# A change to a kernel

A Trainium2 kernel in Tile for eight cores. Each change is traced through the code before it is run; then its result is given, and at the end why.

## The inputs

From the reference program:

~~~python
kernel_name = 'mk_seq_preln_d1_jaxref_r4_aba6a8'
~~~

The reference program's inputs, by name, type and shape, before any split over the cores:

~~~text
L0_attn_x: bfloat16 [8, 1024, 256]
L0_attn_gamma: bfloat16 [256]
L0_attn_Wq: bfloat16 [256, 1024]
L0_attn_Wkv: bfloat16 [256, 2048]
L0_attn_W_bilinear: bfloat16 [16, 64, 64]
L0_attn_Wo: bfloat16 [1024, 256]
L0_ffn_ln1_g: bfloat16 [256]
L0_ffn_ln1_b: bfloat16 [256]
L0_ffn_w1: bfloat16 [1024, 256]
L0_ffn_b1: bfloat16 [1024]
L0_ffn_ln2_g: bfloat16 [1024]
L0_ffn_ln2_b: bfloat16 [1024]
L0_ffn_w2: bfloat16 [256, 1024]
L0_ffn_b2: bfloat16 [256]
~~~

## The kernel

This version passes the check below. Lines that stand in the diff are not repeated here, as marked.

~~~python
import numpy as np
import concourse.bass as bass
import concourse.tile as tile
from concourse import mybir
FP32 = mybir.dt.float32
FP16 = mybir.dt.float16
BF16 = mybir.dt.bfloat16
ACT = mybir.ActivationFunctionType
ALU = mybir.AluOpType
AX = mybir.AxisListType
N = 1024
DIM = 256
NT = 8
NP = 8
EPS = 1e-5
def input_shard_spec():
    return {"L0_attn_x": (("core_a", "core_b", "hbm"), None, None)}
def _tables():
    d = 64
    theta = (1.0 / np.float32(10000.0) ** (np.arange(0, d, 2, dtype=np.float32) / np.float32(d))).astype(np.float32)
    fr = np.arange(N, dtype=np.float32)[:, None] * theta[None, :]
    emb = np.concatenate([fr, fr], axis=-1).astype(np.float32)
    c, s = np.cos(emb).T, np.sin(emb).T
    idx = np.arange(64)
    sgn = np.where(idx % 2 == 0, -1.0, 1.0)[:, None]
# ... lines 26 to 32 stand in the diff
    nc = tc.nc
    I = {k[3:]: v[tuple(slice(None) for _ in v.shape)] for k, v in ins.items()}
    out = outs[0]
    tab_np, sgn_np = _tables()
    tab_d = nc.inline_tensor(tab_np, name="rope_tab")
    sgn_d = nc.inline_tensor(sgn_np, name="row_sign")
    eye_d = nc.inline_tensor(np.eye(128, dtype=np.float16), name="eye16")
    from contextlib import ExitStack
    with ExitStack() as st:
        cp = st.enter_context(tc.sbuf_pool(name="const", bufs=1))
        wp = st.enter_context(tc.sbuf_pool(name="work", bufs=2))
# ... lines 44 to 53 stand in the diff
        wkv = cp.tile([128, 2, 2048], BF16, name="wkv")
        nc.sync.dma_start(out=wkv[:], in_=I["attn_Wkv"].rearrange("(c p) n -> p c n", p=128))
        nc.scalar.dma_start(out=wq[:], in_=I["attn_Wq"].rearrange("(c p) n -> p c n", p=128))
        ident = cp.tile([128, 128], FP16, name="ident")
        nc.gpsimd.dma_start(out=ident[:], in_=eye_d[:, :])
        vecs = cp.tile([128, 6, 2], BF16, name="vecs")
        nc.gpsimd.dma_start(out=vecs[:, 0, :], in_=I["attn_gamma"].rearrange("(c p) -> p c", p=128), allow_slow_non_contiguous=True)
        tab = cp.tile([128, 3, 1024], FP16, name="tab")
        nc.gpsimd.dma_start(out=tab[:], in_=tab_d[:, :, :])
        sgn = cp.tile([128, 1], FP32, name="sgn")
        nc.gpsimd.dma_start(out=sgn[:], in_=sgn_d[:, :])
        bd = cp.tile([128, NP, 128], BF16, name="bd")
        bdp = cp.tile([128, NP, 128], BF16, name="bdp")
        nc.gpsimd.memset(bd[:], 0.0)
        nc.gpsimd.memset(bdp[:], 0.0)
        W = I["attn_W_bilinear"]
        for par in range(2):
            o = 64 * par
            wv_ = W[par::2].rearrange("q d e -> d q e")
            nc.sync.dma_start(out=bd[o:o + 64, :, o:o + 64], in_=wv_)
            nc.sync.dma_start(out=bdp[o:o + 64:2, :, o:o + 64], in_=wv_[1::2])
            nc.sync.dma_start(out=bdp[o + 1:o + 64:2, :, o:o + 64], in_=wv_[0::2])
        wo = cp.tile([128, 8, DIM], BF16, name="wo")
        nc.sync.dma_start(out=wo[:], in_=I["attn_Wo"].rearrange("(c p) n -> p c n", p=128))
        nc.gpsimd.dma_start(out=vecs[:, 1, :], in_=I["ffn_ln1_g"].rearrange("(c p) -> p c", p=128), allow_slow_non_contiguous=True)
        nc.gpsimd.dma_start(out=vecs[:, 2, :], in_=I["ffn_ln1_b"].rearrange("(c p) -> p c", p=128), allow_slow_non_contiguous=True)
        hv = cp.tile([128, 3, 8], BF16, name="hv")
        nc.gpsimd.dma_start(out=hv[:, 0, :], in_=I["ffn_b1"].rearrange("(c p) -> p c", p=128), allow_slow_non_contiguous=True)
        nc.gpsimd.dma_start(out=hv[:, 1, :], in_=I["ffn_ln2_g"].rearrange("(c p) -> p c", p=128), allow_slow_non_contiguous=True)
# ... lines 83 to 149 stand in the diff
                    for c in range(2):
                        nc.tensor.matmul(ps[:, i, :], xnT[:, c, t * 128:(t + 1) * 128],
# ... lines 152 to 335 stand in the diff
~~~

## The check

Each version is built for the chip and then run in the instruction-level simulator with its race detector on. The run must end, and the outputs must be finite and agree with the reference within bounds. A version can fail by a data race, a semaphore race, a deadlock, NaN or inf, wrong values, a read of memory that it has not written, or a refusal by the build. The simulator fills memory that was never written with NaN and refuses most reads of bytes that still belong to an earlier tile. Tile gives a tile its slot at its first write; tiles of one tag take their slots in the order in which the code first writes them, while other ready work may be reordered; a deadlock over slots is found when the kernel is built.

## Change 1, to the kernel above

~~~diff
--- before.py
+++ after.py
@@ -26,7 +26,8 @@
     cos2 = np.concatenate([c, c], 0)
     sin_signed = np.concatenate([s * sgn] * 2, 0)
     sin_partner = np.concatenate([s[idx ^ 1]] * 2, 0)
-    tab = np.stack([cos2, sin_signed, sin_partner], 1).astype(np.float16)
+    perm = (np.arange(128)[None, :] * 8 + np.arange(8)[:, None]).reshape(-1)
+    tab = np.stack([cos2, sin_signed, sin_partner], 1)[:, :, perm].astype(np.float16)
     col = np.where(np.arange(128) % 2 == 0, 1.0, -1.0).astype(np.float32)[:, None]
     return tab, col
 def kernel(tc, ins, outs):
@@ -44,10 +45,11 @@
         dp = st.enter_context(tc.tile_pool(name="dram", bufs=1, space=bass.MemoryType.DRAM))
         psS = st.enter_context(tc.psum_pool(name="psS", bufs=3))
         psM = st.enter_context(tc.psum_pool(name="psM", bufs=2))
+        held = [0]
         def mtile(shape, dt=FP32):
             return psM.tile(shape, dt, name="m", tag="m")
         x_sb = cp.tile([128, NT, DIM], BF16, name="x_sb")
-        xv = I["attn_x"][0].rearrange("(t p) d -> p t d", p=128)
+        xv = I["attn_x"][0].rearrange("(p t) d -> p t d", p=128)
         nc.sync.dma_start(out=x_sb[:, 0:4], in_=xv[:, 0:4])
         nc.scalar.dma_start(out=x_sb[:, 4:8], in_=xv[:, 4:8])
         wq = cp.tile([128, 2, 1024], BF16, name="wq")
@@ -83,67 +85,80 @@
         nc.gpsimd.dma_start(out=hv[:, 2, :], in_=I["ffn_ln2_b"].rearrange("(c p) -> p c", p=128), allow_slow_non_contiguous=True)
         b2bc = cp.tile([128, DIM], BF16, name="b2bc")
         nc.gpsimd.dma_start(out=b2bc[:], in_=I["ffn_b2"].partition_broadcast(128))
-        vecf = cp.tile([128, 3, 2], FP32, name="vecf")
+        ET = mybir.EngineType
+        st.enter_context(tc.manual_schedule(engines={ET.PE, ET.DVE, ET.Activation, ET.Pool, ET.SP}))
         st6 = cp.tile([128, NT, 6], FP32, name="st6")
         mv = cp.tile([128, NT, 2], FP32, name="mv")
-        rr = cp.tile([128, NT, 3], FP32, name="rr")
+        rr = cp.tile([128, NT], FP32, name="rr")
         xnT = cp.tile([128, 2, N], FP16, name="xnT")
+        xh = cp.tile([128, NT, DIM], FP16, name="xh")
         gam = cp.tile([128, 2], FP32, name="gam")
-        nc.vector.tensor_copy(out=gam[:], in_=vecs[:, 0, :])
-        for t in range(NT):
-            nc.vector.bn_stats(out=st6[:, t, :], in_=x_sb[:, t, :])
-            nc.vector.bn_aggr(out=mv[:, t, :], in_=st6[:, t, :])
         mhalf = cp.tile([128, NT], FP32, name="mhalf")
         nc.gpsimd.memset(mhalf[:], -0.5)
-        def double_rstd(var, r, tmp, n):
-            nc.gpsimd.tensor_scalar(out=tmp, in0=var, scalar1=EPS, scalar2=None, op0=ALU.add)
-            nc.gpsimd.tensor_tensor(out=tmp, in0=tmp, in1=mhalf[:, 0:n], op=ALU.pow)
-            nc.gpsimd.tensor_tensor(out=r, in0=tmp, in1=tmp, op=ALU.mult)
-            nc.gpsimd.tensor_tensor(out=r, in0=r, in1=var, op=ALU.mult)
-            nc.gpsimd.tensor_scalar(out=r, in0=r, scalar1=EPS, scalar2=None, op0=ALU.add)
+        nc.gpsimd.tensor_copy(out=gam[:], in_=vecs[:, 0, :])
+        def double_rstd(r, var, n):
+            nc.gpsimd.tensor_scalar(out=r, in0=var, scalar1=1.0 + EPS, scalar2=EPS * EPS, op0=ALU.mult, op1=ALU.add)
             nc.gpsimd.tensor_tensor(out=r, in0=r, in1=mhalf[:, 0:n], op=ALU.pow)
-            nc.gpsimd.tensor_tensor(out=r, in0=r, in1=tmp, op=ALU.mult)
-        double_rstd(mv[:, :, 1], rr[:, :, 0], rr[:, :, 1], NT)
-        with tc.psum_pool(name="psT", bufs=1) if False else ExitStack():
-            xh = cp.tile([128, NT, DIM], FP16, name="xh")
-            for t in range(NT):
+        for h in range(2):
+            for t in range(4 * h, 4 * h + 4):
+                nc.vector.bn_stats(out=st6[:, t, :], in_=x_sb[:, t, :])
+                nc.vector.bn_aggr(out=mv[:, t, :], in_=st6[:, t, :])
+            double_rstd(rr[:, 4 * h:4 * h + 4], mv[:, 4 * h:4 * h + 4, 1], 4)
+        for h in range(2):
+            for t in range(4 * h, 4 * h + 4):
                 nc.vector.tensor_scalar(out=xh[:, t, :], in0=x_sb[:, t, :], scalar1=mv[:, t, 0:1],
-                                        scalar2=rr[:, t, 0:1], op0=ALU.subtract, op1=ALU.mult)
+                                        scalar2=rr[:, t:t + 1], op0=ALU.subtract, op1=ALU.mult)
             for c in range(2):
-                pt = mtile([128, N], FP16)
-                for t in range(NT):
-                    nc.tensor.transpose(out=pt[:, t * 128:(t + 1) * 128], in_=xh[:, t, c * 128:(c + 1) * 128], identity=ident[:])
+                pt = mtile([128, 512], FP16)
+                for i in range(4):
+                    t = 4 * h + i
+                    nc.tensor.transpose(out=pt[:, i * 128:(i + 1) * 128], in_=xh[:, t, c * 128:(c + 1) * 128], identity=ident[:])
                 if c == 0:
-                    nc.vector.tensor_scalar(out=xnT[:, c, :], in0=pt[:], scalar1=gam[:, c:c + 1], scalar2=None, op0=ALU.mult)
+                    nc.vector.tensor_scalar(out=xnT[:, c, h * 512:(h + 1) * 512], in0=pt[:], scalar1=gam[:, c:c + 1], scalar2=None, op0=ALU.mult)
                 else:
-                    nc.scalar.activation(out=xnT[:, c, :], in_=pt[:], func=ACT.Copy, scale=gam[:, c:c + 1])
-        for q in range(NP):
-            pass
-        nc.gpsimd.tensor_scalar(out=bdp[:], in0=bdp[:], scalar1=sgn[:, 0:1], scalar2=None, op0=ALU.mult)
+                    nc.scalar.activation(out=xnT[:, c, h * 512:(h + 1) * 512], in_=pt[:], func=ACT.Copy, scale=gam[:, c:c + 1])
         kt = cp.tile([128, NP, N], FP16, name="kt")
         va = cp.tile([128, NT, 16, 65], FP16, name="va")
-        nc.gpsimd.memset(va[:, :, :, 64:65], 1.0)
         qz = [cp.tile([128, 2, 512], FP16, name=f"qz{p}") for p in range(NP)]
-        for p in range(NP):
-            nc.gpsimd.memset(qz[p][64:128, 0, :], 0.0)
-            nc.gpsimd.memset(qz[p][0:64, 1, :], 0.0)
-        def proj_kv(p):
+        def pool_head():
+            nc.gpsimd.tensor_scalar(out=bdp[:], in0=bdp[:], scalar1=sgn[:, 0:1], scalar2=None, op0=ALU.mult)
+        def pool_head2():
+            nc.gpsimd.memset(va[:, :, :, 64:65], 1.0)
+            for p in range(NP):
+                nc.gpsimd.memset(qz[p][64:128, 0, :], 0.0)
+                nc.gpsimd.memset(qz[p][0:64, 1, :], 0.0)
+        def g_k(p):
             kraw = wp.tile([128, N], FP16, name="kraw")
             for j in range(2):
+                while held[0]:
+                    yield
                 ps = mtile([128, 512])
                 for c in range(2):
                     nc.tensor.matmul(ps[:], wkv[:, c, p * 128:(p + 1) * 128], xnT[:, c, j * 512:(j + 1) * 512], start=c == 0, stop=c == 1)
                 nc.scalar.copy(out=kraw[:, j * 512:(j + 1) * 512], in_=ps[:])
+                yield
             kc = wp.tile([128, N], FP16, name="kc")
             ks = wp.tile([128, N], FP16, name="ks")
-            nc.gpsimd.tensor_tensor(out=kc[:], in0=kraw[:], in1=tab[:, 0, :], op=ALU.mult)
-            nc.vector.tensor_tensor(out=ks[:], in0=kraw[:], in1=tab[:, 2, :], op=ALU.mult)
             for j in range(2):
+                s = slice(j * 512, (j + 1) * 512)
+                nc.gpsimd.tensor_tensor(out=kc[:, s], in0=kraw[:, s], in1=tab[:, 0, s], op=ALU.mult)
+                e = nc.vector if p == 0 else nc.gpsimd
+                e.tensor_tensor(out=ks[:, s], in0=kraw[:, s], in1=tab[:, 2, s], op=ALU.mult)
+            yield
+            yield
+            yield
+            for j in range(2):
+                while held[0]:
+                    yield
                 ps = mtile([128, 512])
                 nc.tensor.matmul(ps[:], bd[:, p, :], kc[:, j * 512:(j + 1) * 512], start=True, stop=False)
                 nc.tensor.matmul(ps[:], bdp[:, p, :], ks[:, j * 512:(j + 1) * 512], start=False, stop=True)
                 nc.scalar.mul(out=kt[:, p, j * 512:(j + 1) * 512], in_=ps[:], mul=0.125)
+                yield
+        def g_v(p):
             for tb in range(2):
+                while held[0]:
+                    yield
                 ps = mtile([128, 4, 128])
                 for i in range(4):
                     t = tb * 4 + i
@@ -152,184 +167,316 @@
                                          wkv[:, c, 1024 + p * 128:1024 + (p + 1) * 128], start=c == 0, stop=c == 1)
                 nc.scalar.copy(out=va[:, tb * 4:(tb + 1) * 4, 2 * p:2 * p + 2, 0:64],
                                in_=ps[:].rearrange("p i (h d) -> p i h d", h=2))
-        def proj_q(p, half):
+                yield
+        def g_q(p, half):
             o = half * 512
+            while held[0]:
+                yield
             ps = mtile([128, 512])
             for c in range(2):
                 nc.tensor.matmul(ps[:], wq[:, c, p * 128:(p + 1) * 128], xnT[:, c, o:o + 512], start=c == 0, stop=c == 1)
             qraw = wp.tile([128, 512], FP16, name="qraw")
             nc.scalar.copy(out=qraw[:], in_=ps[:])
+            yield
             qsw = wp.tile([128, 512], FP16, name="qsw")
             nc.sync.dma_start(out=qsw[0:128:2, :], in_=qraw[1:128:2, :])
             nc.sync.dma_start(out=qsw[1:128:2, :], in_=qraw[0:128:2, :])
             qa = wp.tile([128, 512], FP16, name="qa")
+            nc.gpsimd.tensor_tensor(out=qa[:], in0=qraw[:], in1=tab[:, 0, o:o + 512], op=ALU.mult)
+            yield
+            yield
             qb = wp.tile([128, 512], FP16, name="qb")
-            nc.gpsimd.tensor_tensor(out=qa[:], in0=qraw[:], in1=tab[:, 0, o:o + 512], op=ALU.mult)
             nc.gpsimd.tensor_tensor(out=qb[:], in0=qsw[:], in1=tab[:, 1, o:o + 512], op=ALU.mult)
+            yield
+            yield
             for par in range(2):
                 s = slice(64 * par, 64 * par + 64)
                 nc.vector.tensor_tensor(out=qz[p][s, par, :], in0=qa[s, :], in1=qb[s, :], op=ALU.add)
-        def unit(p, t, attn):
-            P = wp.tile([128, 2, N], FP16, name="P", bufs=3)
-            tl = t % 4
-            for par in range(2):
-                S = psS.tile([128, N], FP32, name="S", tag="S")
-                for j in range(2):
-                    nc.tensor.matmul(S[:, j * 512:(j + 1) * 512], qz[p][:, par, tl * 128:(tl + 1) * 128],
-                                     kt[:, p, j * 512:(j + 1) * 512], start=True, stop=True)
-                nm = wp.tile([128, 1], FP32, name="nm", bufs=6)
-                nc.vector.tensor_reduce(out=nm[:], in_=S[:], axis=AX.X, op=ALU.max, negate=True)
-                nc.scalar.activation(out=P[:, par, :], in_=S[:], func=ACT.Exp, bias=nm[:, 0:1])
-            PT = wp.tile([128, 16, 128], FP16, name="PT", bufs=3)
-            nc.sync.dma_start_transpose(out=PT[:], in_=P[:].rearrange("p a n -> p (a n)"))
-            O = mtile([128, 2, 65])
-            for par in range(2):
-                for c in range(8):
-                    nc.tensor.matmul(O[:, par, :], PT[:, par * 8 + c, :], va[:, c, 2 * p + par, :], start=c == 0, stop=c == 7)
-            rc = wp.tile([128, 2, 1], FP32, name="rc", bufs=4)
-            nc.vector.reciprocal(out=rc[:], in_=O[:, :, 64:65])
-            nc.vector.tensor_tensor(out=attn[:, p * 128:(p + 1) * 128].rearrange("p (h d) -> p h d", h=2),
-                                    in0=O[:, :, 0:64], in1=rc[:].to_broadcast([128, 2, 64]), op=ALU.mult)
+            yield
         w1q = cp.tile([128, 2, 1024], BF16, name="w1q")
-        gp = cp.tile([128, 8, 258], FP16, name="gp")
+        gp = cp.tile([128, 8, 256], FP16, name="gp")
         b1f = cp.tile([128, 8], FP32, name="b1f")
         g1s = cp.tile([128, 2, 2], FP32, name="g1s")
         dbc = cp.tile([128, DIM], FP32, name="dbc")
         sc = cp.tile([128, 8], FP32, name="sc")
         ones_bf = cp.tile([128, 1], BF16, name="ones_bf")
-        nc.gpsimd.memset(ones_bf[:], 1.0)
-        def ffn_prep():
-            with tc.sbuf_pool(name="prep", bufs=1) as pp:
-                w1t = wp.tile([128, 2, 1024], BF16, name="g", tag="g", bufs=1)
-                w2t = pp.tile([128, 8, DIM], BF16, name="w2t")
-                nc.sync.dma_start_transpose(out=w1t[:], in_=I["ffn_w1"])
-                nc.sync.dma_start_transpose(out=w2t[:], in_=I["ffn_w2"])
-                ab = pp.tile([128, 2], FP32, name="ab")
-                nc.vector.tensor_reduce(out=ab[:, 0:1], in_=w1t[:], axis=AX.XY, op=ALU.add, apply_absolute_value=True)
-                nc.vector.tensor_reduce(out=ab[:, 1:2], in_=w2t[:], axis=AX.XY, op=ALU.add, apply_absolute_value=True)
-                onesf = pp.tile([128, 128], FP32, name="onesf")
-                nc.gpsimd.memset(onesf[:], 1.0)
-                pm = mtile([128, 2])
-                nc.tensor.matmul(pm[:], onesf[:], ab[:], start=True, stop=True)
-                mn = pp.tile([128, 2], FP32, name="mn")
-                nc.vector.tensor_scalar(out=mn[:], in0=pm[:], scalar1=1.0 / (1024 * 256), scalar2=EPS, op0=ALU.mult, op1=ALU.max)
-                nc.vector.reciprocal(out=sc[:, 0:2], in_=mn[:])
-                nc.vector.reciprocal(out=sc[:, 2:4], in_=sc[:, 0:2])
-                neg = wp.tile([128, 8 * DIM], BF16, name="gq", tag="gq", bufs=1)
-                w2q = pp.tile([128, 8, DIM], BF16, name="w2q")
-                for src, dst, k in ((w1t[:].rearrange("p a b -> p (a b)"), w1q[:].rearrange("p a b -> p (a b)"), 0),
-                                    (w2t[:].rearrange("p a b -> p (a b)"), w2q[:].rearrange("p a b -> p (a b)"), 1)):
-                    nc.vector.tensor_scalar(out=neg[:], in0=src, scalar1=sc[:, k:k + 1], scalar2=-0.5, op0=ALU.mult, op1=ALU.is_lt)
-                    nc.vector.tensor_scalar(out=dst, in0=src, scalar1=sc[:, k:k + 1], scalar2=0.5, op0=ALU.mult, op1=ALU.is_gt)
-                    nc.vector.tensor_tensor(out=dst, in0=dst, in1=neg[:], op=ALU.subtract)
-                nc.gpsimd.tensor_copy(out=b1f[:], in_=hv[:, 0, :])
-                nc.gpsimd.tensor_scalar(out=g1s[:, 0, :], in0=vecs[:, 1, :], scalar1=sc[:, 2:3], scalar2=None, op0=ALU.mult)
-                nc.gpsimd.tensor_scalar(out=g1s[:, 1, :], in0=vecs[:, 2, :], scalar1=sc[:, 2:3], scalar2=None, op0=ALU.mult)
-                g2 = pp.tile([128, 8, DIM], FP16, name="g2m")
-                g2f = pp.tile([128, 8, 1], FP32, name="g2f")
-                nc.gpsimd.tensor_copy(out=g2f[:, :, 0], in_=hv[:, 1, :])
-                for c in range(8):
-                    nc.vector.tensor_scalar(out=g2[:, c, :], in0=w2q[:, c, :], scalar1=g2f[:, c, :], scalar2=None, op0=ALU.mult)
-                ones16 = pp.tile([128, 128], FP16, name="ones16")
-                nc.gpsimd.memset(ones16[:], 1.0 / 1024)
-                pc = mtile([128, DIM])
-                for c in range(8):
-                    nc.tensor.matmul(pc[:], ones16[:], g2[:, c, :], start=c == 0, stop=c == 7)
-                csum = pp.tile([128, DIM], FP32, name="csum")
-                nc.vector.tensor_copy(out=csum[:], in_=pc[:])
-                for c in range(8):
-                    nc.vector.tensor_tensor(out=gp[:, c, 0:DIM], in0=g2[:, c, :], in1=csum[:], op=ALU.subtract)
-                nc.gpsimd.memset(gp[:, :, DIM:DIM + 2], 1.0)
-                bb = pp.tile([128, 8, 128], BF16, name="bb")
-                nc.gpsimd.tensor_copy(out=bb[:], in_=hv[:, 2, :].unsqueeze(2).to_broadcast([128, 8, 128]))
-                pd = mtile([128, DIM])
-                for c in range(8):
-                    nc.tensor.matmul(pd[:], bb[:, c, :], w2q[:, c, :], start=c == 0, stop=c == 7)
-                nc.vector.scalar_tensor_tensor(out=dbc[:], in0=pd[:], scalar=sc[:, 3:4], in1=b2bc[:], op0=ALU.mult, op1=ALU.add)
+        ones16c = cp.tile([128, 1], FP16, name="ones16c")
+        onesf = cp.tile([128, 128], FP32, name="onesf")
+        ones16 = cp.tile([128, 128], FP16, name="ones16")
+        ab = cp.tile([128, 2], FP32, name="ab")
+        mn = cp.tile([128, 2], FP32, name="mn")
+        g2f = cp.tile([128, 8, 1], FP32, name="g2f")
+        wt = wp.tile([128, 2, 8, DIM], BF16, name="g", tag="g", bufs=1)
+        wz = wp.tile([128, 2, 8, DIM], BF16, name="gq", tag="gq", bufs=1)
+        w1t = wt[:, 0].rearrange("p a b -> p (a b)")
+        w2t = wt[:, 1].rearrange("p a b -> p (a b)")
+        neg = wz[:, 0].rearrange("p a b -> p (a b)")
+        nc.sync.dma_start_transpose(out=w1t.rearrange("p (a b) -> p a b", a=2), in_=I["ffn_w1"])
+        nc.sync.dma_start_transpose(out=wt[:, 1], in_=I["ffn_w2"])
+        def g_prep():
+            nc.gpsimd.memset(ones_bf[:], 1.0)
+            nc.gpsimd.memset(ones16c[:], 1.0)
+            nc.gpsimd.memset(onesf[:], 1.0)
+            nc.gpsimd.memset(ones16[:], 1.0 / 1024)
+            nc.gpsimd.tensor_copy(out=b1f[:], in_=hv[:, 0, :])
+            nc.gpsimd.tensor_copy(out=g2f[:, :, 0], in_=hv[:, 1, :])
+            bb = wp.tile([128, 8, 128], BF16, name="bb", tag="aT")
+            nc.gpsimd.tensor_copy(out=bb[:], in_=hv[:, 2, :].unsqueeze(2).to_broadcast([128, 8, 128]))
+            for k in range(2):
+                nc.vector.tensor_reduce(out=ab[:, k:k + 1], in_=wt[:, k], axis=AX.XY, op=ALU.add, apply_absolute_value=True)
+            yield
+            while held[0]:
+                yield
+            pm = mtile([128, 2])
+            held[0] = 1
+            nc.tensor.matmul(pm[:], onesf[:], ab[:], start=True, stop=True)
+            yield
+            nc.vector.tensor_scalar(out=mn[:], in0=pm[:], scalar1=1.0 / (1024 * 256), scalar2=EPS, op0=ALU.mult, op1=ALU.max)
+            held[0] = 0
+            nc.vector.reciprocal(out=sc[:, 0:2], in_=mn[:])
+            nc.vector.reciprocal(out=sc[:, 2:4], in_=sc[:, 0:2])
+            yield
+            nc.gpsimd.tensor_scalar(out=g1s[:, 0, :], in0=vecs[:, 1, :], scalar1=sc[:, 2:3], scalar2=None, op0=ALU.mult)
+            nc.gpsimd.tensor_scalar(out=g1s[:, 1, :], in0=vecs[:, 2, :], scalar1=sc[:, 2:3], scalar2=None, op0=ALU.mult)
+            for src, dst, k in ((w2t, wz[:, 1].rearrange("p a b -> p (a b)"), 1),
+                                (w1t, w1q[:].rearrange("p a b -> p (a b)"), 0)):
+                nc.vector.tensor_scalar(out=neg, in0=src, scalar1=sc[:, k:k + 1], scalar2=-0.5, op0=ALU.mult, op1=ALU.is_lt)
+                yield
+                nc.vector.tensor_scalar(out=dst, in0=src, scalar1=sc[:, k:k + 1], scalar2=0.5, op0=ALU.mult, op1=ALU.is_gt)
+                yield
+                nc.vector.tensor_tensor(out=dst, in0=dst, in1=neg, op=ALU.subtract)
+                yield
+            w2q = wz[:, 1]
+            g2 = xh
+            for c in range(8):
+                nc.vector.tensor_scalar(out=g2[:, c, :], in0=w2q[:, c, :], scalar1=g2f[:, c, :], scalar2=None, op0=ALU.mult)
+                if c % 4 == 3:
+                    yield
+            yield
+            while held[0]:
+                yield
+            pc = mtile([128, DIM])
+            held[0] = 1
+            for c in range(8):
+                nc.tensor.matmul(pc[:], ones16[:], g2[:, c, :], start=c == 0, stop=c == 7)
+            yield
+            csum = wp.tile([128, DIM], FP16, name="csum", tag="qraw")
+            nc.vector.tensor_copy(out=csum[:], in_=pc[:])
+            held[0] = 0
+            yield
+            for c in range(8):
+                nc.vector.tensor_tensor(out=gp[:, c, 0:DIM], in0=g2[:, c, :], in1=csum[:], op=ALU.subtract)
+                if c % 2 == 1:
+                    yield
+            while held[0]:
+                yield
+            pd = mtile([128, DIM])
+            held[0] = 1
+            for c in range(8):
+                nc.tensor.matmul(pd[:], bb[:, c, :], w2q[:, c, :], start=c == 0, stop=c == 7)
+            yield
+            nc.vector.scalar_tensor_tensor(out=dbc[:], in0=pd[:], scalar=sc[:, 3:4], in1=b2bc[:], op0=ALU.mult, op1=ALU.add)
+            held[0] = 0
+            yield
         every_d = dp.tile([8, 128, NT, DIM], BF16, name="every")
         obuf = cp.tile([128, NT, DIM], BF16, name="obuf")
         x1d = {}
-        hT = {}
-        def post_attn(t, attn, hslot, hTt):
-            aT = wp.tile([128, 8, 128], FP16, name="aT")
+        def g_post(t, attn, hslot, hTt):
+            aT = wp.tile([128, 8, 128], FP16, name="aT", tag="aT")
             nc.sync.dma_start_transpose(out=aT[:], in_=attn[:])
+            yield
+            yield
+            yield
+            yield
+            while held[0]:
+                yield
             py = mtile([128, DIM])
+            held[0] = 1
             for c in range(8):
                 nc.tensor.matmul(py[:], aT[:, c, :], wo[:, c, :], start=c == 0, stop=c == 7)
+            yield
             x1 = wp.tile([128, DIM], FP32, name="x1")
             nc.vector.tensor_tensor(out=x1[:], in0=py[:], in1=x_sb[:, t, :], op=ALU.add)
+            held[0] = 0
             s6 = wp.tile([128, 6], FP32, name="s6")
             m2 = wp.tile([128, 2], FP32, name="m2")
-            r2 = wp.tile([128, 2], FP32, name="r2")
+            r2 = wp.tile([128, 1], FP32, name="r2")
             nc.vector.bn_stats(out=s6[:], in_=x1[:])
             nc.vector.bn_aggr(out=m2[:], in_=s6[:])
-            double_rstd(m2[:, 1:2], r2[:, 0:1], r2[:, 1:2], 1)
+            double_rstd(r2[:], m2[:, 1:2], 1)
+            yield
             xd = wp.tile([128, DIM], FP32, name="xd", bufs=5)
             nc.gpsimd.tensor_tensor(out=xd[:], in0=x1[:], in1=dbc[:], op=ALU.add)
             x1d[t] = xd
+            yield
             xh1 = wp.tile([128, DIM], FP16, name="xh1")
-            nc.vector.tensor_scalar(out=xh1[:], in0=x1[:], scalar1=m2[:, 0:1], scalar2=r2[:, 0:1], op0=ALU.subtract, op1=ALU.mult)
+            nc.vector.tensor_scalar(out=xh1[:], in0=x1[:], scalar1=m2[:, 0:1], scalar2=r2[:], op0=ALU.subtract, op1=ALU.mult)
+            yield
+            while held[0]:
+                yield
             pt = mtile([128, 2, 128], FP16)
             for c in range(2):
                 nc.tensor.transpose(out=pt[:, c, :], in_=xh1[:, c * 128:(c + 1) * 128], identity=ident[:])
             for c in range(2):
-                nc.vector.tensor_scalar(out=hTt[:, c, hslot * 128:(hslot + 1) * 128], in0=pt[:, c, :], scalar1=g1s[:, 0, c:c + 1],
-                                        scalar2=g1s[:, 1, c:c + 1], op0=ALU.mult, op1=ALU.add)
-        def ffn(tiles, hTt):
+                nc.scalar.activation(out=hTt[:, c, hslot * 128:(hslot + 1) * 128], in_=pt[:, c, :], func=ACT.Identity,
+                                     scale=g1s[:, 0, c:c + 1], bias=g1s[:, 1, c:c + 1])
+            yield
+        def g_ffn(tiles, hTt):
             n = 128 * len(tiles)
             g = wp.tile([128, 8, 512], FP16, name="g", tag="g", bufs=1)
             gq = wp.tile([128, 8, 512], BF16, name="gq", tag="gq", bufs=1)
             for hc in range(8):
+                while held[0]:
+                    yield
                 ph = mtile([128, 512])
                 for c in range(2):
                     nc.tensor.matmul(ph[:, 0:n], w1q[:, c, hc * 128:(hc + 1) * 128], hTt[:, c, 0:n], start=c == 0, stop=c == 1)
                 nc.scalar.activation(out=g[:, hc, 0:n], in_=ph[:, 0:n], func=ACT.Gelu, bias=b1f[:, hc:hc + 1])
                 nc.gpsimd.tensor_tensor(out=gq[:, hc, 0:n], in0=g[:, hc, 0:n], in1=g[:, hc, 0:n], op=ALU.mult)
+            yield
+            yield
+            q = {}
             for i, t in enumerate(tiles):
                 s = slice(i * 128, (i + 1) * 128)
-                po = mtile([128, 258])
+                while held[0]:
+                    yield
+                pq = mtile([128, 2])
+                held[0] = 1
                 for hc in range(8):
-                    nc.tensor.matmul(po[:, 0:257], g[:, hc, s], gp[:, hc, 0:257], start=hc == 0, stop=hc == 7)
+                    nc.tensor.matmul(pq[:, 0:1], g[:, hc, s], ones16c[:], start=hc == 0, stop=hc == 7)
                 for hc in range(8):
-                    nc.tensor.matmul(po[:, 257:258], gq[:, hc, s], ones_bf[:], start=hc == 0, stop=hc == 7)
+                    nc.tensor.matmul(pq[:, 1:2], gq[:, hc, s], ones_bf[:], start=hc == 0, stop=hc == 7)
+                yield
                 q = wp.tile([128, 4], FP32, name="q4")
-                nc.vector.tensor_scalar(out=q[:, 0:2], in0=po[:, 256:258], scalar1=1.0 / 1024, scalar2=None, op0=ALU.mult)
+                nc.vector.tensor_scalar(out=q[:, 0:2], in0=pq[:], scalar1=1.0 / 1024, scalar2=None, op0=ALU.mult)
+                held[0] = 0
                 nc.gpsimd.tensor_tensor(out=q[:, 2:3], in0=q[:, 0:1], in1=q[:, 0:1], op=ALU.mult)
                 nc.gpsimd.tensor_tensor(out=q[:, 1:2], in0=q[:, 1:2], in1=q[:, 2:3], op=ALU.subtract)
                 nc.gpsimd.tensor_scalar(out=q[:, 1:2], in0=q[:, 1:2], scalar1=EPS, scalar2=None, op0=ALU.add)
                 nc.gpsimd.tensor_tensor(out=q[:, 1:2], in0=q[:, 1:2], in1=mhalf[:, 0:1], op=ALU.pow)
                 nc.gpsimd.tensor_tensor(out=q[:, 3:4], in0=q[:, 1:2], in1=sc[:, 3:4], op=ALU.mult)
-                nc.vector.scalar_tensor_tensor(out=obuf[:, t, :], in0=po[:, 0:DIM], scalar=q[:, 3:4], in1=x1d[t][:], op0=ALU.mult, op1=ALU.add)
-        attnA = [cp.tile([128, 1024], FP16, name=f"attnA{t}") for t in range(4)]
-        for p in range(NP):
-            proj_q(p, 0)
-            proj_kv(p)
-            for t in range(4):
-                unit(p, t, attnA[t])
-            if p == 2:
-                ffn_prep()
+                while held[0]:
+                    yield
+                po = mtile([128, 256])
+                held[0] = 1
+                for hc in range(8):
+                    nc.tensor.matmul(po[:], g[:, hc, s], gp[:, hc, :], start=hc == 0, stop=hc == 7)
+                yield
+                nc.vector.scalar_tensor_tensor(out=obuf[:, t, :], in0=po[:], scalar=q[:, 3:4], in1=x1d[t][:], op0=ALU.mult, op1=ALU.add)
+                held[0] = 0
+                yield
+        attn = {t: cp.tile([128, 1024], FP16, name=f"attn{t}") for t in range(6)}
+        attn[6], attn[7] = attn[0], attn[1]
         hA = cp.tile([128, 2, 512], FP16, name="hA")
         hB = cp.tile([128, 2, 512], FP16, name="hB")
+        units = [(p, t) for p in range(NP) for t in range(4)] + [(p, t) for t in range(4, 8) for p in range(NP)]
+        LAG = 3
+        starts = {}
+        def at(slot, gen):
+            starts.setdefault(slot, []).append(gen)
+        gk = {p: g_k(p) for p in range(NP)}
+        gq_ = {(p, h): g_q(p, h) for p in range(NP) for h in range(2)}
+        gv = {p: g_v(p) for p in range(NP)}
         for p in range(NP):
-            proj_q(p, 1)
-        for t in range(4, 8):
-            attnB = wp.tile([128, 1024], FP16, name="attnB")
-            for p in range(NP):
-                unit(p, t, attnB)
-            if t == 4:
-                for u in range(4):
-                    post_attn(u, attnA[u], u, hA)
-            if t == 5:
-                ffn([0, 1, 2, 3], hA)
-            post_attn(t, attnB, t - 4, hB)
-        ffn([4, 5, 6, 7], hB)
+            b = 8 * p
+            at(max(b - 13, 0), gk[p])
+            at(max(b - 10, 0), gq_[p, 0])
+            at(b, gv[p])
+            at(b + 12 if p < 7 else 57, gq_[p, 1])
+        at(10, g_prep())
+        for i in range(4):
+            at(2 * (28 + i + LAG) + 3, g_post(i, attn[i], i, hA))
+        at(86, g_ffn([0, 1, 2, 3], hA))
+        for i in range(4, 8):
+            at(2 * (8 * i + 7 + LAG) + 3, g_post(i, attn[i], i - 4, hB))
+        at(146, g_ffn([4, 5, 6, 7], hB))
+        Pt, Ss, Os = {}, {}, {}
+        def finish(g):
+            if g in active:
+                active.remove(g)
+            for _ in g:
+                pass
+        def qk(s):
+            p, t = units[s // 2]
+            if s % 2 == 0:
+                finish(gk[p])
+                finish(gq_[p, t // 4])
+            par, tl = s % 2, t % 4
+            S = psS.tile([128, N], FP32, name="S", tag="S")
+            Ss[s] = S
+            for j in range(2):
+                nc.tensor.matmul(S[:, j * 512:(j + 1) * 512], qz[p][:, par, tl * 128:(tl + 1) * 128],
+                                 kt[:, p, j * 512:(j + 1) * 512], start=True, stop=True)
+        def soft(s):
+            u, par = s // 2, s % 2
+            if par == 0:
+                Pt[u] = wp.tile([128, 2, N], FP16, name="P", tag="P", bufs=4)
+            P, S = Pt[u], Ss.pop(s)
+            nm = wp.tile([128, 1], FP32, name="nm", bufs=6)
+            nc.vector.tensor_reduce(out=nm[:], in_=S[:], axis=AX.X, op=ALU.max, negate=True)
+            nc.scalar.activation(out=P[:, par, :], in_=S[:], func=ACT.Exp, bias=nm[:, 0:1])
+            if par == 1:
+                PT = wp.tile([128, 16, 128], FP16, name="PT", tag="PT", bufs=4)
+                nc.sync.dma_start_transpose(out=PT[:], in_=P[:].rearrange("p a n -> p (a n)"))
+                Pt[u] = PT
+        def pv(s):
+            u, par = s // 2, s % 2
+            p, t = units[u]
+            if par == 0:
+                Os[u] = mtile([128, 2, 65])
+            PT, O = Pt[u], Os[u]
+            for c in range(8):
+                nc.tensor.matmul(O[:, par, :], PT[:, par * 8 + c, :], va[:, c, 2 * p + par, :], start=c == 0, stop=c == 7)
+            if par == 1:
+                Pt.pop(u)
+        def norm(u):
+            p, t = units[u]
+            O = Os.pop(u)
+            rc = wp.tile([128, 2, 1], FP32, name="rc", bufs=4)
+            nc.vector.reciprocal(out=rc[:], in_=O[:, :, 64:65])
+            nc.vector.tensor_tensor(out=attn[t][:, p * 128:(p + 1) * 128].rearrange("p (h d) -> p h d", h=2),
+                                    in0=O[:, :, 0:64], in1=rc[:].to_broadcast([128, 2, 64]), op=ALU.mult)
+        pool_head()
+        active = []
+        k0, q0 = gk[0], gq_[0, 0]
+        next(k0)
+        next(q0)
+        next(k0)
+        next(q0)
+        next(k0)
+        next(q0)
+        pool_head2()
+        for g in (k0, q0):
+            finish(g)
+        next(gk[1])
+        next(gk[1])
+        next(gk[1])
+        next(gq_[1, 0])
+        qk(0)
+        qk(1)
+        for s in range(190):
+            if s + 2 < 128:
+                qk(s + 2)
+            if s < 128:
+                soft(s)
+            if s >= 2 * LAG + 2 and s % 2 == 0 and s // 2 - LAG - 1 < 64:
+                norm(s // 2 - LAG - 1)
+            active.extend(starts.pop(s, []))
+            for g in list(active):
+                try:
+                    next(g)
+                except StopIteration:
+                    active.remove(g)
+            if 0 <= s - 2 * LAG < 128:
+                pv(s - 2 * LAG)
+            if s > 140 and not active and not starts:
+                break
         groups = [list(range(8))]
-        snd = dp.tile([128, NT, DIM], BF16, name="snd")
         with tc.collective(replica_groups=groups, shared_outs=[every_d[:]], sems=1) as cc:
             (recv,) = cc.sems
             inc = cc.remote_dma_broadcast_einops(every_d[:].rearrange("r p t d -> r p (t d)"), obuf[:].rearrange("p t d -> p (t d)"), remote_sem=recv, repeat="R p f -> S R p f")
             cc.wait_inc(recv, inc, acquire=[every_d[:]])
-        ov = out.rearrange("b (t p) d -> b p t d", p=128)
+        ov = out.rearrange("b (p t) d -> b p t d", p=128)
         engs = [nc.sync, nc.scalar, nc.sync, nc.scalar, nc.sync, nc.scalar, nc.sync, nc.scalar]
         for r in range(8):
             engs[r].dma_start(out=ov[r], in_=every_d[r])
~~~

### Trace

1. Hunks in order.
 - `_tables`: columns of `tab` reordered by `perm`. `xv` becomes `(p t)`, and later `ov` does too.
 - `held` flag added.
 - `manual_schedule` over five engines. `vecf` dropped, `rr` is now [128, NT], `double_rstd` is rewritten, and the layernorm and transposes run in halves.
 - The projections become generators `g_k`, `g_v`, `g_q`; the `bdp` scaling moves to `pool_head` and the `va` and `qz` memsets to `pool_head2`.
 - Prep becomes `g_prep`, with weights in `wt`/`wz` (tags "g", "gq"), `bb` on tag "aT", `csum` on tag "qraw", and `g2 = xh`.
 - `g_post` and `g_ffn` yield; `pq` is split from `po`.
 - Attention becomes `qk`, `soft`, `pv`, `norm` driven by a 190-trip loop. P and PT have 4 buffers, and `attn[6], attn[7]` alias 0 and 1.
 - `snd` removed.

2. Token order. `perm` at index t*128+p is 8p+t. `xv` with `(p t)` puts token 8p+t at partition p, tile t, and the transposes put it in column t*128+p. The table matches. Keys and values use one order and no printed line masks, so the softmax sum is unaffected. `ov` with `b (p t) d` returns row 8p+t. Consistent.

3. `double_rstd`. The old form is (v+e)^-1/2 · (v/(v+e)+e)^-1/2 = (v + e·v + e²)^-1/2. The new form is (v(1+e)+e²)^-1/2. They are identical. `mhalf` is memset before use, on the same Pool engine.

4. PSUM space. S is 4 KiB, two banks, times 3 buffers: six banks. `m` takes two. Eight in all, matching the Trainium skill's PSUM page, which gives 8 banks of 2 KiB. `qk(s+2)` precedes `soft(s)`, so S(s), S(s+1), S(s+2) are live and S(s-1) was read one trip earlier. Three slots suffice.

5. Can `m` run out? O is first written by `pv` at even s, written again at s+1, and read by `norm` at s+2: `pv(0)` at 6, `pv(1)` at 7, `norm(0)` at 8 before the generators. One slot belongs to O. A second survives a yield only under `held[0] = 1`, and every other `mtile` stands behind `while held[0]: yield`. At slot 11 `pm` is taken after O's `norm` or beside one O, and at 12 it is read before `held[0] = 0`. `pv` takes its new O after `norm` dropped the old one, so held plus O is two. Tiles not held are evacuated by the next printed instruction. No third live tile arises.

6. Can `finish` spin for ever, since `for _ in g` would loop in Python while `held[0]` is 1? It needs an unfinished `gk` or `gq_` that still has an `mtile` ahead. `g_k` needs 7 resumptions; it starts at 8p-13 and is finished at 8p-2, so it has 11 slots. Only `g_prep` holds before slot 69: it starts at 10, with `pm` held 11 to 12, `pc` 22 to 23, `pd` 28 to 29. `gk[3]` starts at 11, stalls once, runs 12 to 18, and is needed at 22. `gk[5]` stalls at 28 only. `gq_[4,0]` starts at 22, stalls once, and ends at 28, needed at 30. The second-half `gq_` take `mtile` at their first resumption, or at the next where `held[0]` stalls them, by 60. No spin.

7. Order of producers. `gv[p]` starts at 8p and needs two resumptions; `pv` first reads that p at 8p+6. The ones column is set by `pool_head2`. `qz[p]` zeros come there too, before the adds of `q0`, which has had three resumptions. Second-half overwrite: `gq_[7,1]` starts at 57, so its add falls in 62; the last first-half use, `qk(63)`, is in 61. It is needed at 76. That is the tightest case and it holds.

8. Work tags.
 - PT of unit u is written in slot 2u+1 and last read in 2u+7; PT u+4 is written in 2u+9, so four slots hold.
 - `csum` is written at 23 and last read at 27; beside it lives only the `qraw` of `gq_[4,0]`, written at 23 later in the same trip. The next `qraw` comes at 29, because 28 stalls. Two slots hold.
 - `bb` is written at 10 and read at 28, and the first `aT` comes at 65.
 - `aT`: posts 0, 1, 2 start at 65, 67, 69. At 69 post 0 is earlier in `active` and issues its `py` matmuls before post 2 takes a slot. At 71 the same holds for posts 1 and 3.
 - `x1`: post 0 writes at 70 and reads last at 72, where post 1 writes its own.

9. "g" and "gq". `wt`, `wz` are 8 KiB, as are `g` and `gq`. Prep ends about 30 and the first ffn starts at 86. It shares `held` with post 4 from 91, stalls briefly, and ends around 105; the second starts at 146. `xd` has 5 buffers: four for tiles 0 to 3, the fifth for post 4 near 95, and post 5 needs one near 109, after the first ffn. Holds.

10. Post inputs. Unit 28+i is normed at 64+2i and post i starts at 65+2i. Post 3 fills `hA` near 79, before 86. Unit 63 is normed at 134; post 7 starts at 135, fills `hB` at 143, and ffn begins at 146. `attn[6]` is first written at slot 104, long after post 0's transpose at 65 in code order, and Tile tracks that dependency. The loop breaks only when `starts` and `active` are empty, past 159.

11. Prep arithmetic. `w2q` in `wz[:, 1]` and `neg` in `wz[:, 0]` do not overlap. `g2 = xh` overwrites data whose transposes come earlier in the code. `wt` slices keep the old transposed shapes. `csum` in FP16 rounds a small mean; the effect is slight. `dbc` is ready at 29, before `xd` at 71.

12. Accumulation. `pq[:, 0:1]` closes before `pq[:, 1:2]` opens in the same bank. The PSUM page says a first matmul clears bits and not data, so the closed sum survives. The same covers the two halves of O and the four groups of `g_v`. Transposes write FP16 at unit step and even length, which that page allows.

13. Operand rules. No new Pool operand lies in PSUM: `kraw`, `qraw`, `r2` are all SBUF. The Identity activation takes [128,1] scale and bias, which the ScalarE page permits. All DMA transposes issue from `nc.sync`, one stream.

14. Space. Constants come to about 117 KiB. Work adds kraw, kc, ks 12, q tiles 8, P and PT 32, g and gq 16, aT 4, x1, xd and xh1 8: about 80. Near 197 KiB against about 208, so the margin exceeds 5 KiB.

15. In-order engines. Every wait points to an instruction earlier in the code, and every slot is released by earlier accessors, so program order on five engines forms no cycle. How `manual_schedule` treats the closing collective is not printed; the collective lines themselves are unchanged.

16. Weighing. No fault was found. The riskiest access is the second-half write of `qz[7]` in slot 62, closed by `at(b + 12 if p < 7 else 57, gq_[p, 1])` against `qk(63)` in 61; next is the two-slot `m` tag, closed by the `held` loops. The forecast is a pass, with residual doubt over slots under the manual schedule.

Verdict before the run: it passes the check (chance of passing: 80 in 100).

### Result

The version passed the check.

## Why change 1 passed

A near version read memory that it had not written, or went out of bounds:

~~~text
concourse.bass_interp.WorkerFailure: Worker process crashed during simulation: 1 (exit code 1), 2 (exit code 1), 3 (exit code 1), 4 (exit code 1), 5 (exit code 1), 6 (exit code 1), 7 (exit code 1), 8 (exit code 1)
Worker 1 raised RuntimeError: Attempt to read data for sbuf tensor qz1_209 (id: 28) accessed memory that's partially uninitialized
(The other workers' errors are in this exception's `raised`, and on stderr.)
~~~

From that version to this one (the hunks that bear on the fault; one other is left out):

~~~diff
--- before.py
+++ after.py
@@ -375,15 +375,14 @@
         def at(slot, gen):
             starts.setdefault(slot, []).append(gen)
+        gk = {p: g_k(p) for p in range(NP)}
+        gq_ = {(p, h): g_q(p, h) for p in range(NP) for h in range(2)}
+        gv = {p: g_v(p) for p in range(NP)}
         for p in range(NP):
             b = 8 * p
-            if p == 1:
-                at(0, g_k(1))
-                at(1, g_q(1, 0))
-            elif p > 1:
-                at(b - 13, g_k(p))
-                at(b - 10, g_q(p, 0))
-            at(b, g_v(p))
-            at(b + 12 if p < 7 else b + 2, g_q(p, 1)) if p < 7 else at(b - 2, g_q(p, 1))
-        at(3, g_prep())
+            at(max(b - 13, 0), gk[p])
+            at(max(b - 10, 0), gq_[p, 0])
+            at(b, gv[p])
+            at(b + 12 if p < 7 else 57, gq_[p, 1])
+        at(10, g_prep())
         for i in range(4):
             at(2 * (28 + i + LAG) + 3, g_post(i, attn[i], i, hA))
@@ -393,6 +392,14 @@
         at(146, g_ffn([4, 5, 6, 7], hB))
         Pt, Ss, Os = {}, {}, {}
+        def finish(g):
+            if g in active:
+                active.remove(g)
+            for _ in g:
+                pass
         def qk(s):
             p, t = units[s // 2]
+            if s % 2 == 0:
+                finish(gk[p])
+                finish(gq_[p, t // 4])
             par, tl = s % 2, t % 4
             S = psS.tile([128, N], FP32, name="S", tag="S")
@@ -431,5 +438,6 @@
                                     in0=O[:, :, 0:64], in1=rc[:].to_broadcast([128, 2, 64]), op=ALU.mult)
         pool_head()
-        k0, q0 = g_k(0), g_q(0, 0)
+        active = []
+        k0, q0 = gk[0], gq_[0, 0]
         next(k0)
         next(q0)
@@ -440,9 +448,11 @@
         pool_head2()
         for g in (k0, q0):
-            for _ in g:
-                pass
+            finish(g)
+        next(gk[1])
+        next(gk[1])
+        next(gk[1])
+        next(gq_[1, 0])
         qk(0)
         qk(1)
-        active = []
         for s in range(190):
             if s + 2 < 128:
~~~

The easiest place to break is pair 1's ramp-up. `qk(8)` is its first reader and is issued in trip 6, ahead of that trip's generators. `g_q` reaches its `qz` adds only at its sixth resumption.

The near version used `at(1, g_q(1, 0))`: resumptions in trips 1 to 6, so the adds were written after `qk(8)` in trip 6. At that read `qz[1]` held only the zeros from `pool_head2`, which fits the message: `qz1_209` "partially uninitialized". By the code, `kt[1]` was late too (trips 6 and 7, because `g_prep` from trip 3 stalls `g_k(1)` in trip 5), though the message does not name it.

Here `next(gq_[1, 0])` and three `next(gk[1])` run before the loop, and both start at trip 0. The adds land in trip 4 and the `kt[1]` halves in trips 2 and 3. `finish(gk[p])` and `finish(gq_[p, t // 4])` in `qk` stand behind this as a guard. `g_prep` now starts at 10.

The rule comes from the code and the message: without a manual dependency, in unrolled code like this, Tile makes a read wait for a write issued before it, not for one issued after it.

The near version also started `g_q(7, 1)` at 54. Its adds in trip 59 would have replaced the half that `qk(62)` and `qk(63)` still needed (not run). The 57 moves them to 62, after `qk(63)` in 61.

On a chip. No chip run of this version is shown, and a pass in the simulator leaves that open.

The trace in hindsight. The forecast was right. Step 7 decided most of it: its check of `gq_[7,1]` at 57 recounts correctly and closes a real risk. But it never followed `gq_[1,0]` into `qk(8)`, the place where the near version failed, and step 6's "starts at 8p-13" covers only p of 2 and above, since p = 1 starts at 0 already primed.

Step 9 is false in "ends around 105": the last `obuf` write of the first `g_ffn` falls in trip 100, so its conclusion on `xd` stands. Step 5's "every other `mtile`" is too wide: the layernorm's `pt` has no `held` loop, but it is written before any O or held tile exists, so the bound of two stands.

Step 15 rested on a guess about `manual_schedule`, whose rules are not printed. The result settles that this version builds and runs in the simulator.

To carry over. When producers become generators stepped by a loop, count for the first pair and the last the resumption that writes each buffer against the trip that issues its first reader, including the order within the trip and any stalls.
